# A change to a kernel

A Trainium2 kernel in raw Bass. Each change is traced through the code before it is run; then its result is given, and at the end why.

## The inputs

From the reference program:

~~~python
kernel_name = 'mk_adaln_ffn_d1_seqx_r4_6805c0'
~~~

The reference program's inputs, by name, type and shape:

~~~text
x: float32 [128, 64, 1024]
itok_B_78_3631: int32 [128]
L0_cond_log_dt: float32 [64]
L0_cond_C: float32 [64, 64, 2]
L0_cond_log_A_real: float32 [64, 64]
L0_cond_A_imag: float32 [64, 64]
L0_cond_D: float32 [64]
L0_ffn_router_weight: float32 [64, 1024]
L0_ffn_router_bias: float32 [64]
L0_ffn_expert_bias: float32 [64, 1024]
~~~

## The kernel

This version passes the check below. Parts that the changes do not touch are left out, as marked.

~~~python
from contextlib import ExitStack
import numpy as np
import concourse.bass as bass
from concourse import mybir
F32 = mybir.dt.float32
F32R = mybir.dt.float32r
# ... lines 7 to 12 stand in the diff
NC = L // P
HALF = NC // 2
G = H // 2
UNROLL = 4
HB = 2 * UNROLL
NI, NA = 64, L // 64
NJ = NI + 2 * NA
ROW = P + L
ROUND = 1.5 * 2.0 ** 23
# ... lines 22 to 27 left out
def inverse_two_pi_parts():
    x = 1.0 / (2.0 * np.pi)
    c1 = np.round(x * 2 ** 14) / 2 ** 14
    c2 = np.round((x - c1) * 2 ** 26) / 2 ** 26
    return float(c1), float(c2), float(x - c1 - c2)
def build(nc, x, x_rev, lens, modes, d_skip, router, router_bias, expert_bias, steps, offsets, l_index,
          identity, out):
    ctx = ExitStack()
    with ctx:
        def sb(name, shape, dt=F32):
            return ctx.enter_context(nc.sbuf_tensor(name, shape, dt))
        def ps(name, shape):
# ... lines 40 to 54 stand in the diff
        len_f = sb("len_f", [P, B])
        l_idx = sb("l_idx", [P, NC])
        rwt = sb("rwt", [P, NC, E])
        rbias = sb("rbias", [P, 1])
        ebt = sb("ebt", [P, L])
        ebt_hi = sb("ebt_hi", [P, L], F32R)
        ebt_lo = sb("ebt_lo", [P, L], F32R)
# ... lines 62 to 68 stand in the diff
        escore = sb("escore", [P, 2, E])
        esum = sb("esum", [P, 2])
        rsum = sb("rsum", [P, 2])
        dropped = sb("dropped", [P, 2, E])
        kept = sb("kept", [P, 2, E])
        weight2 = sb("weight2", [P, 2, 2, E])
        weight_t = sb("weight_t", [P, 2 * B], F32R)
        md = sb("md", [P, 5, H])
        dsk = sb("dsk", [1, H])
        st = sb("st", [P, NJ])
        off = sb("off", [P, NJ])
        cx = sb("cx", [P, 24, H])
        qx = sb("qx", [P, 6, H])
        cb_hi = sb("cb_hi", [P, H], F32R)
        ci = sb("ci", [P, 2, H], I32)
        turn_hi = sb("turn_hi", [P, H])
        turn_lo = sb("turn_lo", [P, H])
        decay = sb("decay", [P, H])
        coef_own = sb("coef_own", [P, H])
        coef_oth = sb("coef_oth", [P, H])
        ph = sb("ph", [P, HB, NJ])
        ph_int = sb("ph_int", [P, HB, NJ])
        ph_lo = sb("ph_lo", [P, HB, NJ])
        dec = sb("dec", [P, HB, NI + NA])
        sn = sb("sn", [P, HB, NJ])
        ex = sb("ex", [P, HB, NI + NA])
        w_own = sb("w_own", [P, HB, NA])
# ... lines 96 to 103 stand in the diff
        bias_p = ps("bias_p", [P, 2, 2, 2 * B])
        logit_p = bank_t[:, 0:256]
        weight_p = bank_t[:, 256:512]
# ... lines 107 to 117 stand in the diff
        steps_loaded = sem("steps_loaded")
        consts_loaded = sem("consts_loaded")
        zeros_made = sem("zeros_made")
        pad_written = sem("pad_written")
        filter_written = sem("filter_written")
        const_step = sem("const_step")
        const_hi = sem("const_hi")
        mask_ready = sem("mask_ready")
# ... lines 126 to 129 left out
        head_dve = sem("head_dve")
        head_act = sem("head_act")
        tab_pool = sem("tab_pool")
        tab_dve = sem("tab_dve")
# ... lines 134 to 142 stand in the diff
        z_half = sem("z_half")
# ... lines 144 to 150 stand in the diff
        drop_done = sem("drop_done")
        kept_step = sem("kept_step")
# ... lines 153 to 156 left out
        expert_hi_ready = sem("expert_hi_ready")
        expert_lo_ready = sem("expert_lo_ready")
# ... lines 159 to 161 left out
        mixed = sem("mixed")
        final = sem("final")
        last_final = sem("last_final")
        block = ctx.enter_context(nc.Block())
        def run(eng, group, last):
            for g in range(UNROLL):
                group(g, 0, g)
            with eng.Fori(1, G // UNROLL - 1, 1) as it:
                for k in range(UNROLL):
                    group(it * UNROLL + k, it, k)
            for g in range(G - UNROLL, last):
                group(g, g // UNROLL, g % UNROLL)
        def bias_in(g, half):
            if isinstance(g, int) and g >= G - 2 and half == 1:
                return y[g % 2][:, :, :].rearrange("p (t q j) b -> p t q (j b)", t=2, q=2)
            return bias_p[:, :, :, :]
        def there(g):
            return 0 <= g < G if isinstance(g, int) else True
# ... lines 180 to 188 stand in the diff
            sp.dma_start(rwt[:, :, :], router).then_inc(consts_loaded, 16)
            sp.dma_start(rbias[:, :], router_bias).then_inc(consts_loaded, 16)
            sp.dma_start(ebt[:, :], expert_bias).then_inc(consts_loaded, 16)
            sp.dma_start(ident[:, :], identity).then_inc(consts_loaded, 16)
            sp.dma_start(us[1][:, :, :, :], x_rev[1]).then_inc(u_loaded[1], 16)
# ... lines 194 to 242 stand in the diff
            nc.gpsimd.memset(ones[:, :].bitcast(F32), 1.0).then_inc(zeros_made, 1)
            def tables(nb, c0=0, c1=HB, done=tab_pool):
                n = c1 - c0
                hs = slice(c0, c1) if isinstance(nb, int) and nb == 0 else bass.ts(nb, HB)
                if not (isinstance(nb, int) and nb == 0):
                    pool.wait_ge(tab_dve, 10 * nb)
                def along_steps(a, width=NJ):
                    return a[:, hs].unsqueeze(2).broadcast_to([P, n, width])
                def for_channels(a, width=NJ):
                    return a[:, 0:width].unsqueeze(1).broadcast_to([P, n, width])
                nc.gpsimd.tensor_tensor(ph[:, c0:c1, :], along_steps(turn_hi), for_channels(st), ALU.mult)\
                  .then_inc(done, 1)
                nc.gpsimd.tensor_tensor(ph_lo[:, c0:c1, :], along_steps(turn_lo), for_channels(st), ALU.mult)\
                  .then_inc(done, 1)
                pool.wait_ge(done, 4 * nb + 1)
                nc.gpsimd.tensor_tensor(ph[:, c0:c1, :], ph[:, c0:c1, :], for_channels(off), ALU.add)\
# ... lines 259 to 274 stand in the diff
                nc.gpsimd.tensor_tensor(o, a, b, op).then_inc(quotient_step, 1)
            pool.wait_ge(modes_loaded, 16)
# ... lines 277 to 284 left out
            step(5, q[2], q[2], q[3], ALU.subtract)
            step(6, q[4], c_im, are, ALU.mult)
            step(7, q[5], c_re, aim, ALU.mult)
            step(8, q[4], q[4], q[5], ALU.add)
# ... lines 289 to 311 stand in the diff
                act.wait_ge(u_loaded[k % 2], 32 * it + 16 * (k // 2) + 16)
                if not (isinstance(g, int) and g < 2):
                    act.wait_ge(conv_half, 4 * g - 4)
# ... lines 315 to 336 stand in the diff
            act.wait_ge(const_hi, 3)
            nc.scalar.activation(cx[:, 10, :], cx[:, 9, :], ACT.Sin, scale=TWO_PI).then_inc(const_hi, 1)
            nc.scalar.activation(cx[:, 11, :], cx[:, 9, :], ACT.Sin, scale=TWO_PI / 2).then_inc(const_hi, 1)
            act.wait_ge(head_pool, 4)
            nc.scalar.activation(ex[:, 0:2, :], dec[:, 0:2, :], ACT.Exp).then_inc(head_act, 1)
# ... lines 342 to 381 stand in the diff
                        ins = nc.scalar.activation(escore[:, j, :], token[:, j, :], ACT.Exp,
                                                   bias=neg_max[:, j:j + 1], accum_out=esum[:, j:j + 1])
# ... lines 384 to 389 stand in the diff
            steps_done = [0]
            def link(ins, behind=0):
                steps_done[0] += 1
                ins.then_inc(const_step, 1)
# ... lines 394 to 396 left out
            def ts(o, a, s1, s2, op0, op1, behind=0):
                link(nc.vector.tensor_scalar(o, a, s1, s2, op0, op1), behind)
            def stt(o, a, s, b, op0, op1, behind=0):
                link(nc.vector.scalar_tensor_tensor(o, a, s, b, op0, op1), behind)
            steady = (tab_pool, tab_dve, tab_act)
            head = (head_pool, head_dve, head_act)
            def reduce_phases(nb, c0, c1, from_pool, done, from_act, steps):
                t, whole, low = (a[:, c0:c1, :] for a in (ph, ph_int, ph_lo))
                for n in steps:
                    if n == 0:
                        dve.wait_ge(from_pool, 4 * nb + 3)
                    else:
                        dve.wait_ge(done, 10 * nb + n)
                    if n in (0, 3):
                        ins = nc.vector.tensor_scalar(whole, t, ROUND, ROUND, ALU.add, ALU.subtract)
                    elif n in (1, 4):
                        ins = nc.vector.tensor_tensor(t, t, whole, ALU.subtract)
                    else:
                        ins = nc.vector.tensor_tensor(t, t, low, ALU.add)
                    ins.then_inc(done, 1)
            def make_tables(nb, c0, c1, from_pool, done, from_act):
                n = c1 - c0
                hs = slice(c0, c1) if isinstance(nb, int) and nb == 0 else bass.ts(nb, HB)
                dve.wait_ge(from_act, 2 * nb + 2)
                if not (isinstance(nb, int) and nb == 0):
                    dve.wait_ge(filter_mm, UNROLL * nb)
                nc.vector.tensor_tensor(tab_v[:, c0:c1, :], sn[:, c0:c1, 0:NI], ex[:, c0:c1, 0:NI], ALU.mult)\
                  .then_inc(done, 1)
                nc.vector.tensor_tensor(w_own[:, c0:c1, :], sn[:, c0:c1, NI:NI + NA],
                                        coef_own[:, hs].unsqueeze(2).broadcast_to([P, n, NA]), ALU.mult)\
                  .then_inc(done, 1)
                nc.vector.tensor_tensor(w_oth[:, c0:c1, :], sn[:, c0:c1, NI + NA:NJ],
                                        coef_oth[:, hs].unsqueeze(2).broadcast_to([P, n, NA]), ALU.mult)\
                  .then_inc(done, 1)
                dve.wait_ge(done, 10 * nb + 8)
                nc.vector.tensor_tensor(w_own[:, c0:c1, :], w_own[:, c0:c1, :], w_oth[:, c0:c1, :], ALU.add)\
                  .then_inc(done, 1)
                dve.wait_ge(done, 10 * nb + 9)
# ... lines 435 to 460 left out
            dve.sem_inc(exps_ready, 1)
            tt(c[0], aim, dt, ALU.mult)
            dve.sem_inc(const_hi, 1)
            stt(decay[:, :], are, -1.0, dt, ALU.mult, ALU.mult)
            c1, c2, c3 = inverse_two_pi_parts()
# ... lines 466 to 482 left out
            ts(c[5], bh, c2, None, ALU.mult, ALU.bypass)
            tt(c[3], c[3], c[5], ALU.add, behind=1)
            stt(q, q, EXP_SERIES[2], rest, ALU.add, ALU.mult, behind=1)
            ts(turn_hi[:, :], c[3], ROUND18, ROUND18, ALU.add, ALU.subtract, behind=1)
            stt(q, q, EXP_SERIES[3], rest, ALU.add, ALU.mult, behind=1)
            tt(c[2], c[2], turn_hi[:, :], ALU.subtract, behind=1)
# ... lines 489 to 497 left out
            dve.sem_inc(turns_ready, 1)
            tt(c[8], turn_hi[:, :], turn_lo[:, :], ALU.add, behind=1)
            stt(c[18], two_k, -1.0, c[18], ALU.add, ALU.add, behind=1)
            ts(c[7], c[8], ROUND, ROUND, ALU.add, ALU.subtract)
            tt(c[9], c[8], c[7], ALU.subtract)
            dve.sem_inc(const_hi, 1)
# ... lines 504 to 507 left out
            reduce_phases(0, 0, 2, *head, steps=(0,))
# ... lines 509 to 511 left out
            reduce_phases(0, 0, 2, *head, steps=(1,))
            tt(c[20], c[19], c[17], ALU.mult, behind=1)
            reduce_phases(0, 0, 2, *head, steps=(2,))
            tt(c[5], c[6], c[21], ALU.mult, behind=1)
            reduce_phases(0, 0, 2, *head, steps=(3,))
            tt(c[20], c[20], c[18], ALU.add, behind=1)
            reduce_phases(0, 0, 2, *head, steps=(4,))
# ... lines 519 to 521 left out
            tt(coef_own[0:N, :], cx[0:N, 3, :], cx[0:N, 5, :], ALU.add, behind=1)
            stt(coef_own[N:P, :], cx[N:P, 3, :], -1.0, cx[N:P, 5, :], ALU.mult, ALU.subtract, behind=1)
# ... lines 524 to 531 stand in the diff
                                        u_hi[k % 2][:, :, :, :].bitcast(F32), ALU.subtract)\
                  .then_inc(u_lo_ready, 1)
# ... lines 534 to 550 stand in the diff
                nc.vector.tensor_scalar(neg_max[:, :], top8[:, :, 0], -1.0, None, ALU.mult, ALU.bypass)\
                  .then_inc(max_step, 1)
                for j in range(2):
# ... lines 554 to 559 stand in the diff
                nc.vector.scalar_tensor_tensor(kept[:, :, :], dropped[:, :, :], LOWEST, escore[:, :, :],
                                               ALU.is_equal, ALU.mult).then_inc(kept_step, 1)
                dve.wait_ge(kept_step, 2 * g + 2)
                if not (isinstance(g, int) and g == 0):
                    dve.wait_ge(weight_mm, g)
                nc.vector.tensor_tensor(weight2[:, :, :, :], kept[:, :, :].unsqueeze(2).broadcast_to([P, 2, 2, E]),
                                        rsum[:, :].unsqueeze(2).unsqueeze(3).broadcast_to([P, 2, 2, E]), ALU.mult)\
                  .then_inc(weights_ready, 1)
            def low_weights(g):
                dve.wait_ge(weight_hi_ready, g + 1)
                nc.vector.tensor_tensor(weight_t[E:P, :], weight_p[E:P, :], weight_t[E:P, :].bitcast(F32),
                                        ALU.subtract).then_inc(weight_t_ready, 1)
            def scale(g, k, half):
                dve.wait_ge(wsum_mm, g + 1)
                zv = zs[k % 4][:, half * HALF:(half + 1) * HALF, :, :].rearrange("p c j b -> p c (j b)")
                nc.vector.tensor_tensor(zv, zv, wsum_p.unsqueeze(1).broadcast_to([P, HALF, 2 * B]), ALU.mult)\
                  .then_inc(scaled, 1)
            def mix(g, k, half):
                cs = slice(half * HALF, (half + 1) * HALF)
                dve.wait_ge(scaled, 2 * g + half + 1)
                dve.wait_ge(bias_mm, 2 * g + half + 1)
                zv = zs[k % 4][:, cs, :, :].rearrange("p (q t) j b -> p q t (j b)", t=2)
                nc.vector.tensor_tensor(zv, zv, bias_in(g, half).rearrange("p t q n -> p q t n"), ALU.add)\
# ... lines 583 to 657 stand in the diff
        def _(pe):
            def filters_of(g, it, k):
                if isinstance(g, int) and g == 0:
                    pe.wait_ge(head_dve, 10)
                else:
                    pe.wait_ge(tab_dve, 10 * (it + k // UNROLL) + 10)
                    pe.wait_ge(k_copied, g)
                if not (isinstance(g, int) and g < 4):
                    pe.wait_ge(scaled, 2 * g - 6)
                for j in range(2):
                    hb = 2 * (k % UNROLL) + j
                    ins = nc.tensor.matmul(filter_p[:, j * NI:(j + 1) * NI], tab_w[:, hb, :], tab_v[:, hb, :],
                                           start=True, stop=True)
# ... lines 671 to 696 stand in the diff
                        ins = nc.tensor.matmul(logit_p[odd * E:(odd + 1) * E, :], rwt[:, 2 * q + odd, :],
                                               zs[k % 4][:, 2 * q + odd, :, :], start=(q == 0),
                                               stop=(q == NC // 2 - 1))
                ins.then_inc(logits_mm, 1)
            def tokens(g):
                pe.wait_ge(logit_t_ready, g + 1)
                for j in range(2):
                    ins = nc.tensor.transpose(token_p[:, j * P:(j + 1) * P], logit_t[:, j * B:(j + 1) * B],
                                              ident[:, :])
                ins.then_inc(token_mm, 1)
            def weights(g):
                pe.wait_ge(weights_ready, g + 1)
                if not (isinstance(g, int) and g == 0):
                    pe.wait_ge(weight_t_ready, g)
                for j in range(2):
                    ins = nc.tensor.transpose(weight_p[:, j * B:(j + 1) * B],
                                              weight2[:, j, :, :].rearrange("p t e -> p (t e)"), ident[:, :])
                ins.then_inc(weight_mm, 1)
            def weight_sums(g):
                if not (isinstance(g, int) and g == 0):
                    pe.wait_ge(scaled, 2 * g)
                pe.wait_ge(k_copied, min(g + 4, G) if isinstance(g, int) else g + 4)
                pe.wait_ge(weight_t_ready, g + 1)
                nc.tensor.matmul(wsum_p, ones[:, :], weight_t[:, :], start=True, stop=True)\
                  .then_inc(wsum_mm, 1)
            def bias(g, half):
                if isinstance(g, int) and g == 0 and half == 0:
                    pe.wait_ge(expert_lo_ready, 1)
                if isinstance(g, int) and g >= G - 2 and half == 1:
                    pe.wait_ge(z_half, 4 * G)
                elif not (isinstance(g, int) and g == 0 and half == 0):
                    pe.wait_ge(mixed, 2 * g + half)
                for q in range(2):
                    for odd in range(2):
                        cols = bass.ts(4 * half + 2 * q + odd, P)
                        nc.tensor.matmul(bias_in(g, half)[:, odd, q, :], ebt_hi[:, cols], weight_t[:, :],
                                         start=True, stop=False)
                        ins = nc.tensor.matmul(bias_in(g, half)[:, odd, q, :], ebt_lo[:, cols], weight_t[:, :],
# ... lines 735 to 750 stand in the diff
                    tokens(g - 1)
                if there(g - 2):
                    bias(g - 2, 1)
                convolve(g, it, k, 1, 0)
                if there(g + 2):
                    filters_of(g + 2, it, k + 2)
                convolve(g, it, k, 1, 1)
# ... lines 758 to 767 stand in the diff
            bias(G - 1, 0)
            bias(G - 1, 1)
def kernel(x, itok_B_78_3631, L0_cond_log_dt, L0_cond_C, L0_cond_log_A_real, L0_cond_A_imag, L0_cond_D,
# ... lines 771 to 780 left out
    modes = np.stack([np.broadcast_to(log_dt, (P, H)), twice(log_a), twice(a_im), twice(c_in[:, :, 0]),
                      twice(c_in[:, :, 1])], axis=1)
    steps = np.concatenate([np.arange(NI), NI * np.arange(NA), NI * np.arange(NA)])
    cosine_first = np.repeat([0.25, 0.0], N)[:, None]
    offsets = np.concatenate([np.broadcast_to(cosine_first, (P, NI + NA)),
                              np.broadcast_to(0.25 - cosine_first, (P, NA))], axis=1)
    by_group = x.reshape(B, G, 2, NC, P).transpose(1, 4, 3, 2, 0)
    sent = {
        "x": by_group.reshape(G, P, 2 * L),
        "x_rev": by_group[:, ::-1].reshape(G, P, 2 * L),
        "lens": np.broadcast_to(length, (P, B)),
        "modes": modes,
        "d_skip": d.reshape(1, H),
        "router": rw.reshape(E, NC, P).transpose(2, 1, 0),
        "router_bias": np.concatenate([rb, np.zeros(E, rb.dtype)]).reshape(P, 1),
        "expert_bias": np.concatenate([eb, eb], axis=0),
        "steps": np.broadcast_to(steps, (P, NJ)).astype(f32),
        "offsets": offsets.astype(f32),
        "l_index": (np.arange(P)[:, None] + P * np.arange(NC)[None, :]).astype(f32),
# ... lines 800 to 803 left out
    aps = {name: nc.dram_tensor(f"in_{name}", a.shape, mybir.dt.from_np(a.dtype), kind="ExternalInput").ap()
           for name, a in sent.items()}
    out = nc.dram_tensor("out_dram", (G, P, 2 * L), F32, kind="ExternalOutput").ap()
# ... lines 807 to 809 left out
    return got.reshape(G, P, NC, 2, B).transpose(4, 0, 3, 2, 1).reshape(B, H, L)
~~~

## The check

Each version is built for the chip and then run in the instruction-level simulator with its race detector on. The run must end, and the outputs must be finite and agree with the reference within bounds. A version can fail by a data race, a semaphore race, a deadlock, NaN or inf, wrong values, a read of memory that it has not written, or a refusal by the build. The simulator fills memory that was never written with NaN and refuses most reads of bytes that still belong to an earlier tile.

## Change 1, to the kernel above

~~~diff
--- before.py
+++ after.py
@@ -7,6 +7,7 @@
 I32 = mybir.dt.int32
 ALU = mybir.AluOpType
 ACT = mybir.ActivationFunctionType
+AXIS = mybir.AxisListType
 P = 128
 B, H, L = 128, 64, 1024
 N, E, TOP = 64, 64, 8
@@ -40,15 +41,12 @@
             return ctx.enter_context(nc.psum_tensor(name, shape, F32))
         def sem(name):
             return ctx.enter_context(nc.semaphore(name))
-        filters = nc.dram_tensor("filters", [H, ROW], F32, kind="Internal").ap()
-        toeplitz = bass.AP(filters.tensor, filters.offset + 1, [[ROW, H], [1, P], [1, L]])
-        xs = [sb(f"xs{i}", [P, NC, 2, B]) for i in range(2)]
+        filters = nc.dram_tensor("filters", [H * 2, ROW], F32, kind="Internal").ap()
+        toeplitz = bass.AP(filters.tensor, filters.offset + 1, [[2 * ROW, H], [1, P], [ROW, 2], [1, L]])
         us = [sb(f"us{i}", [P, NC, 2, B]) for i in range(2)]
         u_hi = [sb(f"u_hi{i}", [P, NC, 2, B], F32R) for i in range(2)]
         u_lo = [sb(f"u_lo{i}", [P, NC, 2, B], F32R) for i in range(2)]
-        toe = [sb(f"toe{i}", [P, L]) for i in range(4)]
-        toe_hi = [sb(f"toe_hi{i}", [P, L], F32R) for i in range(2)]
-        toe_lo = [sb(f"toe_lo{i}", [P, L], F32R) for i in range(2)]
+        toe = [sb(f"toe{i}", [P, 2, L], F32R) for i in range(4)]
         zs = [sb(f"zs{i}", [P, NC, 2, B]) for i in range(4)]
         mask = sb("mask", [P, NC, B])
         len_i = sb("len_i", [P, B], I32)
@@ -62,7 +60,6 @@
         ident = sb("ident", [P, P])
         ones = sb("ones", [P, P], F32R)
         logit_t = sb("logit_t", [P, 2 * B])
-        halves = sb("halves", [P, 2, 2, E])
         token = sb("token", [P, 2, E])
         top8 = sb("top8", [P, 2, TOP])
         neg_max = sb("neg_max", [P, 2])
@@ -96,8 +93,9 @@
         w_oth = sb("w_oth", [P, HB, NA])
         tab_v = sb("tab_v", [P, HB, NI])
         tab_w = sb("tab_w", [P, HB, NA])
-        k_sb = sb("k_sb", [NA, 2, NI])
-        zeros = sb("zeros", [H, P])
+        k_full = sb("k_full", [NA, 2, NI])
+        k_parts = sb("k_parts", [NA, 2, 2, NI], F32R)
+        zeros = sb("zeros", [H * 2, P])
         y = [ps(f"y{i}", [P, NC, B]) for i in range(2)]
         bank_t = ps("bank_t", [P, 512])
         bank_s = ps("bank_s", [P, 512])
@@ -107,11 +105,10 @@
         token_p = bank_t[:, 0:256]
         wsum_p = bank_s[:, 0:256]
         filter_p = bank_s[0:NA, 256:384]
-        x_loaded = [sem(f"x_loaded{i}") for i in range(2)]
+        x_added = [sem(f"x_added{i}") for i in range(2)]
+        x_last_loaded = sem("x_last_loaded")
         u_loaded = [sem(f"u_loaded{i}") for i in range(2)]
         first_loaded = sem("first_loaded")
-        first_hi_ready = sem("first_hi_ready")
-        first_lo_ready = sem("first_lo_ready")
         toe_loaded = [sem(f"toe_loaded{i}") for i in range(4)]
         out_stored = [sem(f"out_stored{i}") for i in range(4)]
         modes_loaded = sem("modes_loaded")
@@ -134,9 +131,9 @@
         tab_act = sem("tab_act")
         filter_mm = sem("filter_mm")
         k_copied = sem("k_copied")
-        k_full = sem("k_full")
-        toe_hi_ready = sem("toe_hi_ready")
-        toe_lo_ready = sem("toe_lo_ready")
+        k_skipped = sem("k_skipped")
+        k_hi_ready = sem("k_hi_ready")
+        k_lo_ready = sem("k_lo_ready")
         u_hi_ready = sem("u_hi_ready")
         u_lo_ready = sem("u_lo_ready")
         conv_half = sem("conv_half")
@@ -144,7 +141,6 @@
         logits_mm = sem("logits_mm")
         logit_t_ready = sem("logit_t_ready")
         token_mm = sem("token_mm")
-        halves_ready = sem("halves_ready")
         token_ready = sem("token_ready")
         max_step = sem("max_step")
         exp_done = sem("exp_done")
@@ -180,9 +176,9 @@
         @block.sync
         def _(sp):
             sp.dma_start(md[:, :, :], modes).then_inc(modes_loaded, 16)
-            sp.dma_start(us[0][:, :, :, :], x_rev[0]).then_inc(u_loaded[0], 16)
             sp.dma_start(st[:, :], steps).then_inc(steps_loaded, 16)
             sp.dma_start(off[:, :], offsets).then_inc(steps_loaded, 16)
+            sp.dma_start(us[0][:, :, :, :], x_rev[0]).then_inc(u_loaded[0], 16)
             sp.dma_start(dsk[:, :], d_skip).then_inc(steps_loaded, 16)
             sp.dma_start(len_i[:, :], lens).then_inc(consts_loaded, 16)
             sp.dma_start(l_idx[:, :], l_index).then_inc(consts_loaded, 16)
@@ -194,49 +190,47 @@
             sp.wait_ge(zeros_made, 1)
             sp.dma_start(filters[:, 0:P], zeros[:, :]).then_inc(pad_written, 16)
             def write_filter(g):
-                sp.wait_ge(k_full, g + 1)
-                sp.dma_start(filters[bass.ts(g, 2), P:ROW].rearrange("s (a i) -> a s i", a=NA), k_sb[:, :, :])\
-                  .then_inc(filter_written, 16)
+                sp.wait_ge(k_lo_ready, g + 1)
+                sp.dma_start(filters[bass.ts(g, 4), P:ROW].rearrange("r (a i) -> a r i", a=NA),
+                             k_parts[:, :, :, :].bitcast(F32).rearrange("a s t i -> a (s t) i")).then_inc(filter_written, 16)
             def load_toeplitz(g, k):
+                sp.wait_ge(filter_written, 16 * g + 16)
                 for j in range(2):
                     slot = (2 * k + j) % 4
                     if not (isinstance(g, int) and g < 2):
-                        sp.wait_ge(toe_lo_ready, 2 * g + j - 3)
-                    if j == 0:
-                        sp.wait_ge(filter_written, 16 * g + 16)
-                    sp.dma_start(toe[slot][:, :], toeplitz[2 * g + j]).then_inc(toe_loaded[slot], 16)
+                        sp.wait_ge(conv_half, 4 * g - 6 + 2 * j)
+                    sp.dma_start(toe[slot][:, :, :].bitcast(F32), toeplitz[2 * g + j]).then_inc(toe_loaded[slot], 16)
             sp.wait_ge(pad_written, 16)
             write_filter(0)
             sp.wait_ge(filter_written, 16)
             for half in range(2):
                 cols = slice(half * L // 2, (half + 1) * L // 2)
-                sp.dma_start(toe[0][:, cols], toeplitz[0][:, cols])\
+                sp.dma_start(toe[0][:, :, cols].bitcast(F32), toeplitz[0][:, :, cols])\
                   .then_inc(toe_loaded[0] if half else first_loaded, 16)
-            sp.dma_start(toe[1][:, :], toeplitz[1]).then_inc(toe_loaded[1], 16)
-            write_filter(1)
+            sp.dma_start(toe[1][:, :, :].bitcast(F32), toeplitz[1]).then_inc(toe_loaded[1], 16)
             def group(g, it, k):
                 if there(g + 2):
                     sp.wait_ge(u_lo_ready, g + 1)
                     sp.dma_start(us[k % 2][:, :, :, :], x_rev[g + 2]).then_inc(u_loaded[k % 2], 16)
+                elif isinstance(g, int) and g == G - 2:
+                    sp.wait_ge(u_lo_ready, G - 1)
+                    sp.dma_start(us[0][:, :, :, :], x[G - 1]).then_inc(x_last_loaded, 16)
                 if there(g + 1):
+                    write_filter(g + 1)
                     load_toeplitz(g + 1, k + 1)
-                if there(g - 2):
-                    for half in range(2):
-                        if half == 1 and not there(g - 1):
-                            sp.wait_ge(last_final, 1)
-                        else:
-                            sp.wait_ge(final, 2 * g - 3 + half)
-                        cs = slice(half * HALF, (half + 1) * HALF)
-                        sp.dma_start(out[g - 2].rearrange("p (c n) -> p c n", c=NC)[:, cs, :],
-                                     zs[(k - 2) % 4][:, cs, :, :].rearrange("p c j b -> p c (j b)"))\
-                          .then_inc(out_stored[(k - 2) % 4], 16)
-                if there(g):
-                    sp.dma_start(xs[k % 2][:, :, :, :], x[g]).then_inc(x_loaded[k % 2], 16)
-                if there(g + 2):
-                    write_filter(g + 2)
+                if there(g - 3):
+                    sp.wait_ge(x_added[(k - 3) % 2], 32 * it + 16 * ((k - 3) // 2) + 16)
+                    sp.dma_start(out[g - 3], zs[(k - 3) % 4][:, :, :, :].rearrange("p c j b -> p (c j b)"))\
+                      .then_inc(out_stored[(k - 3) % 4], 16)
             run(sp, group, G + 2)
+            for half in range(2):
+                sp.wait_ge(last_final if half else final, 1)
+                cs = slice(half * HALF, (half + 1) * HALF)
+                sp.dma_start(out[G - 1].rearrange("p (c n) -> p c n", c=NC)[:, cs, :],
+                             zs[(G - 1) % 4][:, cs, :, :].rearrange("p c j b -> p c (j b)"))\
+                  .then_inc(out_stored[(G - 1) % 4], 16)
             for i in range(4):
-                sp.wait_ge(out_stored[i], 32 * (G // 4))
+                sp.wait_ge(out_stored[i], 16 * (G // 4) + (16 if i == (G - 1) % 4 else 0))
         @block.gpsimd
         def _(pool):
             nc.gpsimd.memset(zeros[:, :], 0.0).then_inc(zeros_made, 1)
@@ -259,16 +253,10 @@
                   .then_inc(done, 1)
                 nc.gpsimd.tensor_tensor(dec[:, c0:c1, :], along_steps(decay, NI + NA), for_channels(st, NI + NA),
                                         ALU.mult).then_inc(done, 1)
-            def residual(g, it, k, half):
-                cs = slice(half * HALF, (half + 1) * HALF)
-                pool.wait_ge(x_loaded[k % 2], 32 * it + 16 * (k // 2) + 16)
-                pool.wait_ge(mixed, 2 * g + half + 1)
-                nc.gpsimd.tensor_tensor(zs[k % 4][:, cs, :, :], zs[k % 4][:, cs, :, :], xs[k % 2][:, cs, :, :],
-                                        ALU.add).then_inc(final, 1)
-            def split_toeplitz(g, k, j):
-                pool.wait_ge(toe_hi_ready, 2 * g + j + 1)
-                nc.gpsimd.tensor_tensor(toe_lo[j][:, :], toe[(2 * k + j) % 4][:, :], toe_hi[j][:, :].bitcast(F32),
-                                        ALU.subtract).then_inc(toe_lo_ready, 1)
+            def add_x(g, k):
+                pool.wait_ge(mixed, 2 * g + 2)
+                nc.gpsimd.dma_start(zs[k % 4][:, :, :, :].rearrange("p c j b -> p (c j b)"), x[g], accum_op=ALU.add)\
+                  .then_inc(x_added[k % 2], 16)
             def step(n, o, a, b, op):
                 if n:
                     pool.wait_ge(quotient_step, n)
@@ -289,23 +277,19 @@
             pool.wait_ge(turns_ready, 1)
             pool.wait_ge(steps_loaded, 48)
             tables(0, 0, 2, head_pool)
+            pool.wait_ge(head_dve, 10)
             tables(0, 2, HB)
-            pool.wait_ge(u_hi_ready, 1)
-            nc.gpsimd.tensor_tensor(u_lo[0][:, :, :, :], us[0][:, :, :, :], u_hi[0][:, :, :, :].bitcast(F32),
-                                    ALU.subtract).then_inc(u_lo_ready, 1)
-            pool.wait_ge(toe_lo_ready, 1)
             def group(g, it, k):
-                if there(g):
-                    split_toeplitz(g, k, 1)
-                if there(g - 2):
-                    residual(g - 2, it, k - 2, 0)
-                if there(g + 1):
-                    split_toeplitz(g + 1, k + 1, 0)
-                if there(g - 2) and there(g - 1):
-                    residual(g - 2, it, k - 2, 1)
                 if k == 0 and there(g + UNROLL):
                     tables(it + 1)
-            run(pool, group, G + 2)
+                if there(g - 2):
+                    add_x(g - 2, k - 2)
+            run(pool, group, G + 1)
+            cs = slice(0, HALF)
+            pool.wait_ge(x_last_loaded, 16)
+            pool.wait_ge(mixed, 2 * G - 1)
+            nc.gpsimd.tensor_tensor(zs[(G - 1) % 4][:, cs, :, :], zs[(G - 1) % 4][:, cs, :, :], us[0][:, cs, :, :],
+                                    ALU.add).then_inc(final, 1)
         @block.scalar
         def _(act):
             def split(g, it, k):
@@ -315,22 +299,21 @@
                 nc.scalar.activation(u_hi[k % 2][:, :, :, :], us[k % 2][:, :, :, :], ACT.Copy)\
                   .then_inc(u_hi_ready, 1)
             def tables(nb, c0=0, c1=HB):
+                act.wait_ge(tab_pool, 4 * nb + 4)
+                nc.scalar.activation(ex[:, c0:c1, :], dec[:, c0:c1, :], ACT.Exp).then_inc(tab_act, 1)
                 act.wait_ge(tab_dve, 10 * nb + 5)
                 nc.scalar.activation(sn[:, c0:c1, :], ph[:, c0:c1, :], ACT.Sin, scale=TWO_PI).then_inc(tab_act, 1)
-                act.wait_ge(tab_pool, 4 * nb + 4)
-                nc.scalar.activation(ex[:, c0:c1, :], dec[:, c0:c1, :], ACT.Exp).then_inc(tab_act, 1)
             def take_filter(g):
+                act.wait_ge(filter_mm, g + 1)
+                if not (isinstance(g, int) and g == 0):
+                    act.wait_ge(k_lo_ready, g)
+                nc.scalar.activation(k_full[:, :, :].rearrange("a j i -> a (j i)"), filter_p, ACT.Copy)\
+                  .then_inc(k_copied, 1)
+            def round_filter(g):
+                act.wait_ge(k_skipped, g + 1)
                 if not (isinstance(g, int) and g == 0):
                     act.wait_ge(filter_written, 16 * g)
-                act.wait_ge(filter_mm, g + 1)
-                nc.scalar.activation(k_sb[:, :, :].rearrange("a j i -> a (j i)"), filter_p, ACT.Copy)\
-                  .then_inc(k_copied, 1)
-            def split_toeplitz(g, it, k, j):
-                slot = (2 * k + j) % 4
-                act.wait_ge(toe_loaded[slot], 32 * it + 16 * ((2 * k + j) // 4) + 16)
-                if not (isinstance(g, int) and g == 0):
-                    act.wait_ge(conv_half, 4 * g + 2 * j - 2)
-                nc.scalar.activation(toe_hi[j][:, :], toe[slot][:, :], ACT.Copy).then_inc(toe_hi_ready, 1)
+                nc.scalar.activation(k_parts[:, :, 0, :], k_full[:, :, :], ACT.Copy).then_inc(k_hi_ready, 1)
             act.wait_ge(const_hi, 1)
             nc.scalar.activation(cb_hi[:, :], cx[:, 0, :], ACT.Copy).then_inc(const_hi, 1)
             split(0, 0, 0)
@@ -342,40 +325,26 @@
             act.wait_ge(head_dve, 5)
             nc.scalar.activation(sn[:, 0:2, :], ph[:, 0:2, :], ACT.Sin, scale=TWO_PI).then_inc(head_act, 1)
             take_filter(0)
-            tables(0, 2)
+            round_filter(0)
             act.wait_ge(consts_loaded, 96)
             nc.scalar.activation(ebt_hi[:, :], ebt[:, :], ACT.Copy).then_inc(expert_hi_ready, 1)
-            for half in range(2):
-                cols = slice(half * L // 2, (half + 1) * L // 2)
-                act.wait_ge(toe_loaded[0] if half else first_loaded, 16)
-                nc.scalar.activation(toe_hi[0][:, cols], toe[0][:, cols], ACT.Copy).then_inc(first_hi_ready, 1)
-            act.wait_ge(first_hi_ready, 2)
-            act.sem_inc(toe_hi_ready, 1)
+            tables(0, 2)
             take_filter(1)
+            round_filter(1)
             def group(g, it, k):
                 if there(g - 2):
                     act.wait_ge(weight_mm, g - 1)
                     if not (isinstance(g, int) and g == 2):
                         act.wait_ge(bias_mm, 2 * (g - 2))
                     nc.scalar.activation(weight_t[:, :], weight_p, ACT.Copy).then_inc(weight_hi_ready, 1)
-                if there(g):
-                    split_toeplitz(g, it, k, 1)
+                if there(g + 1):
+                    split(g + 1, it, k + 1)
                 if there(g - 1):
                     act.wait_ge(logits_mm, g)
                     nc.scalar.activation(logit_t[:, :], logit_p, ACT.Identity, bias=rbias[:, 0:1])\
                       .then_inc(logit_t_ready, 1)
-                if there(g + 1):
-                    split(g + 1, it, k + 1)
                 if k == 2 and there(g + UNROLL - k):
                     tables(it + 1)
-                if there(g - 1):
-                    act.wait_ge(token_mm, g)
-                    if not (isinstance(g, int) and g == 1):
-                        act.wait_ge(token_ready, g - 1)
-                    nc.scalar.activation(halves[:, :, :, :].rearrange("p j t e -> p (j t e)"), token_p, ACT.Copy)\
-                      .then_inc(halves_ready, 1)
-                if there(g + 1):
-                    split_toeplitz(g + 1, it, k + 1, 0)
                 if there(g - 1):
                     act.wait_ge(max_step, 3 * g)
                     for j in range(2):
@@ -384,6 +353,7 @@
                     ins.then_inc(exp_done, 1)
                 if there(g + 2):
                     take_filter(g + 2)
+                    round_filter(g + 2)
             run(act, group, G + 2)
         @block.vector
         def _(dve):
@@ -524,8 +494,12 @@
             tt(coef_oth[:, :], c[8], c[7], ALU.subtract)
             def add_skip(g):
                 dve.wait_ge(k_copied, g + 1)
-                nc.vector.tensor_tensor(k_sb[0:1, :, 0], k_sb[0:1, :, 0], dsk[0:1, bass.ts(g, 2)], ALU.add)\
-                  .then_inc(k_full, 1)
+                nc.vector.tensor_tensor(k_full[0:1, :, 0], k_full[0:1, :, 0], dsk[0:1, bass.ts(g, 2)], ALU.add)\
+                  .then_inc(k_skipped, 1)
+            def split_filter(g):
+                dve.wait_ge(k_hi_ready, g + 1)
+                nc.vector.tensor_tensor(k_parts[:, :, 1, :], k_full[:, :, :], k_parts[:, :, 0, :].bitcast(F32),
+                                        ALU.subtract).then_inc(k_lo_ready, 1)
             def split(g, k):
                 dve.wait_ge(u_hi_ready, g + 1)
                 nc.vector.tensor_tensor(u_lo[k % 2][:, :, :, :], us[k % 2][:, :, :, :],
@@ -534,17 +508,18 @@
             def masked(g, it, k, j, half):
                 cs = slice(half * HALF, (half + 1) * HALF)
                 if j == 0 and half == 0 and not (isinstance(g, int) and g < 4):
-                    dve.wait_ge(out_stored[k], 32 * it)
+                    dve.wait_ge(out_stored[k], 16 * it)
                 dve.wait_ge(conv_half, 4 * g + 2 * j + half + 1)
                 nc.vector.tensor_tensor(zs[k][:, cs, j, :], y[j][:, cs, :], mask[:, cs, :], ALU.mult)\
                   .then_inc(z_half, 1)
             def add_logits(g):
-                dve.wait_ge(halves_ready, g + 1)
+                dve.wait_ge(token_mm, g + 1)
                 if not (isinstance(g, int) and g == 0):
                     dve.wait_ge(exp_done, g)
-                nc.vector.tensor_tensor(token[:, :, :], halves[:, :, 0, :], halves[:, :, 1, :], ALU.add)\
-                  .then_inc(token_ready, 1)
-            def softmax(g):
+                nc.vector.tensor_reduce(token[:, :, :], token_p.rearrange("p (j t e) -> p j e t", j=2, t=2), AXIS.X,
+                                        ALU.add).then_inc(token_ready, 1)
+            def top(g):
+                dve.wait_ge(token_ready, g + 1)
                 for j in range(2):
                     nc.vector.max(top8[:, j, :], token[:, j, :]).then_inc(max_step, 1)
                 dve.wait_ge(max_step, 3 * g + 2)
@@ -554,6 +529,7 @@
                     ins = nc.vector.match_replace(out=dropped[:, j, :], in_to_replace=top8[:, j, :],
                                                   in_values=token[:, j, :], imm_value=LOWEST)
                 ins.then_inc(drop_done, 1)
+            def weigh(g):
                 dve.wait_ge(exp_done, g + 1)
                 nc.vector.reciprocal(rsum[:, :], esum[:, :]).then_inc(kept_step, 1)
                 dve.wait_ge(drop_done, g + 1)
@@ -583,75 +559,72 @@
                   .then_inc(mixed, 1)
             def last_residual():
                 cs = slice(HALF, NC)
-                dve.wait_ge(x_loaded[(G - 1) % 2], 16 * (G // 2))
+                dve.wait_ge(x_last_loaded, 16)
                 dve.wait_ge(mixed, 2 * G)
                 nc.vector.tensor_tensor(zs[(G - 1) % 4][:, cs, :, :], zs[(G - 1) % 4][:, cs, :, :],
-                                        xs[(G - 1) % 2][:, cs, :, :], ALU.add).then_inc(last_final, 1)
+                                        us[0][:, cs, :, :], ALU.add).then_inc(last_final, 1)
             make_tables(0, 0, 2, *head)
-            reduce_phases(0, 2, HB, *steady, steps=(0, 1))
             add_skip(0)
-            reduce_phases(0, 2, HB, *steady, steps=(2, 3, 4))
+            split_filter(0)
+            split(0, 0)
+            reduce_phases(0, 2, HB, *steady, steps=(0, 1, 2, 3, 4))
             dve.wait_ge(consts_loaded, 96)
             nc.vector.tensor_copy(len_f[:, :], len_i[:, :]).then_inc(mask_ready, 1)
             dve.wait_ge(mask_ready, 1)
             for cc in range(NC):
                 nc.vector.tensor_scalar(mask[:, cc, :], len_f[:, :], l_idx[:, cc:cc + 1], None, ALU.is_gt,
                                         ALU.bypass).then_inc(mask_ready, 1)
+            dve.wait_ge(mask_ready, 1 + NC)
             make_tables(0, 2, HB, *steady)
-            for half in range(2):
-                cols = slice(half * L // 2, (half + 1) * L // 2)
-                dve.wait_ge(first_hi_ready, half + 1)
-                nc.vector.tensor_tensor(toe_lo[0][:, cols], toe[0][:, cols], toe_hi[0][:, cols].bitcast(F32),
-                                        ALU.subtract).then_inc(first_lo_ready, 1)
-            dve.wait_ge(first_lo_ready, 2)
-            dve.sem_inc(toe_lo_ready, 1)
-            dve.wait_ge(mask_ready, 1 + NC)
-            dve.wait_ge(expert_hi_ready, 1)
-            nc.vector.tensor_tensor(ebt_lo[:, :], ebt[:, :], ebt_hi[:, :].bitcast(F32), ALU.subtract)\
-              .then_inc(expert_lo_ready, 1)
-            add_skip(1)
             def group(g, it, k):
                 tables_next = there(g + UNROLL - k)
                 if there(g - 2):
                     low_weights(g - 2)
+                if isinstance(g, int) and g == 0:
+                    add_skip(1)
                 masked(g, it, k, 0, 0)
+                if there(g + 1):
+                    split(g + 1, k + 1)
+                if there(g + 1):
+                    split_filter(g + 1)
+                if isinstance(g, int) and g == 0:
+                    dve.wait_ge(expert_hi_ready, 1)
+                    nc.vector.tensor_tensor(ebt_lo[:, :], ebt[:, :], ebt_hi[:, :].bitcast(F32), ALU.subtract)\
+                      .then_inc(expert_lo_ready, 1)
                 if there(g - 2):
                     scale(g - 2, k - 2, 0)
+                    mix(g - 2, k - 2, 0)
                     scale(g - 2, k - 2, 1)
-                    mix(g - 2, k - 2, 0)
-                if tables_next and k == 1:
-                    reduce_phases(it + 1, 0, HB, *steady, steps=(0, 1))
-                if there(g + 1):
-                    split(g + 1, k + 1)
-                masked(g, it, k, 0, 1)
                 if tables_next and k == 2:
                     make_tables(it + 1, 0, HB, *steady)
+                masked(g, it, k, 0, 1)
                 if there(g - 1):
                     add_logits(g - 1)
-                    dve.wait_ge(token_ready, g)
+                    top(g - 1)
                 if there(g - 2):
                     mix(g - 2, k - 2, 1)
                 if there(g - 1):
-                    softmax(g - 1)
-                if tables_next and k == 1:
-                    reduce_phases(it + 1, 0, HB, *steady, steps=(2, 3, 4))
+                    weigh(g - 1)
                 masked(g, it, k, 1, 0)
                 if there(g + 2):
                     add_skip(g + 2)
+                if tables_next and k == 0:
+                    reduce_phases(it + 1, 0, HB, *steady, steps=(0, 1))
+                if tables_next and k == 1:
+                    reduce_phases(it + 1, 0, HB, *steady, steps=(2, 3, 4))
                 masked(g, it, k, 1, 1)
             run(dve, group, G)
             low_weights(G - 2)
             scale(G - 2, UNROLL - 2, 0)
+            mix(G - 2, UNROLL - 2, 0)
+            add_logits(G - 1)
+            top(G - 1)
             scale(G - 2, UNROLL - 2, 1)
-            add_logits(G - 1)
-            dve.wait_ge(token_ready, G)
-            softmax(G - 1)
-            mix(G - 2, UNROLL - 2, 0)
+            weigh(G - 1)
+            mix(G - 2, UNROLL - 2, 1)
             low_weights(G - 1)
-            mix(G - 2, UNROLL - 2, 1)
             for half in range(2):
                 scale(G - 1, UNROLL - 1, half)
-            for half in range(2):
                 mix(G - 1, UNROLL - 1, half)
             last_residual()
         @block.tensor
@@ -671,26 +644,27 @@
                 ins.then_inc(filter_mm, 1)
             def convolve(g, it, k, j, half):
                 first = HALF * half
-                if isinstance(g, int) and g == 0 and j == 0:
-                    pe.wait_ge(first_lo_ready, half + 1)
-                elif half == 0:
-                    pe.wait_ge(toe_lo_ready, 2 * g + j + 1)
+                slot = (2 * k + j) % 4
+                if isinstance(g, int) and g == 0 and j == 0 and half == 0:
+                    pe.wait_ge(first_loaded, 16)
+                elif half == 0 or (isinstance(g, int) and g == 0):
+                    pe.wait_ge(toe_loaded[slot], 32 * it + 16 * (k // 2) + 16)
                 if half == 0 and j == 0:
                     pe.wait_ge(u_lo_ready, g + 1)
                 if not (isinstance(g, int) and g == 0):
                     pe.wait_ge(z_half, 4 * g + 2 * j + half - 3)
-                parts = ((toe_hi[j], u_hi[k % 2]), (toe_hi[j], u_lo[k % 2]), (toe_lo[j], u_hi[k % 2]))
+                parts = ((0, u_hi[k % 2]), (0, u_lo[k % 2]), (1, u_hi[k % 2]))
                 work = [(0, 0)] + [(d, p) for d in range(1, first + HALF) for p in range(3)] + [(0, 1), (0, 2)]
                 for n, (d, p) in enumerate(work):
-                    tile, u = parts[p]
+                    part, u = parts[p]
                     lo, hi = max(first, d), first + HALF
-                    ins = nc.tensor.matmul(y[j][:, lo:hi, :], tile[:, d * P:(d + 1) * P],
+                    ins = nc.tensor.matmul(y[j][:, lo:hi, :], toe[slot][:, part, d * P:(d + 1) * P],
                                            u[:, lo - d:hi - d, j, :], start=(n == 0), stop=(n == len(work) - 1))
                 ins.then_inc(conv_half, 1)
             def logits(g, k):
                 pe.wait_ge(z_half, 4 * g + 4)
                 if not (isinstance(g, int) and g == 0):
-                    pe.wait_ge(halves_ready, g)
+                    pe.wait_ge(token_ready, g)
                     pe.wait_ge(weight_t_ready, g)
                 for q in range(NC // 2):
                     for odd in range(2):
@@ -735,16 +709,16 @@
                                                start=False, stop=True)
                 ins.then_inc(bias_mm, 1)
             filters_of(0, 0, 0)
-            filters_of(1, 0, 1)
             pe.wait_ge(consts_loaded, 96)
             pe.wait_ge(zeros_made, 2)
             def group(g, it, k):
                 convolve(g, it, k, 0, 0)
-                if there(g - 2):
-                    weight_sums(g - 2)
+                if isinstance(g, int) and g == 0:
+                    filters_of(1, 0, 1)
                 if there(g - 1):
                     logits(g - 1, k - 1)
                 if there(g - 2):
+                    weight_sums(g - 2)
                     bias(g - 2, 0)
                 convolve(g, it, k, 0, 1)
                 if there(g - 1):
@@ -758,10 +732,10 @@
                 if there(g - 1):
                     weights(g - 1)
             run(pe, group, G)
+            logits(G - 1, UNROLL - 1)
             weight_sums(G - 2)
-            logits(G - 1, UNROLL - 1)
+            bias(G - 2, 0)
             tokens(G - 1)
-            bias(G - 2, 0)
             bias(G - 2, 1)
             weights(G - 1)
             weight_sums(G - 1)
~~~

### Trace

1. Hunks in order.
- Names: `AXIS` added.
- Buffers: `filters` gets 2H rows and `toeplitz` 4 dims; `xs`, `toe_hi`, `toe_lo`, `halves` go; `toe` becomes 4 × [P,2,L] F32R; `k_sb` becomes `k_full` and `k_parts`; `zeros` gets 128 rows.
- Semaphores: `x_added[2]`, `x_last_loaded`, `k_skipped`, `k_hi_ready`, `k_lo_ready` replace the Toeplitz, `x_loaded` and halves ones.
- SP: filters written as hi/lo rows, loads gated by `conv_half`, outputs stored whole at `g - 3`, the last in two halves.
- Pool: `add_x` is an accumulating DMA; Toeplitz splitting goes; one last half-add stays.
- ACT: `take_filter` plus `round_filter`; exp before sine.
- DVE: `split_filter`; `tensor_reduce` on `token_p`; `softmax` cut into `top` and `weigh`; reordering.
- PE: `toe` read directly; `filters_of(1)`, `logits`, `weight_sums` and `bias` move.

2. Space and shapes. Per partition `xs` frees 16 KiB and the hi/lo tiles 16 KiB; `toe` adds 16 KiB. The total shrinks. `toeplitz` reaches 1+127+1023 = 1151 in a 1152-element row. `bass.ts(g, 4)` covers rows 4g..4g+3, which is (s t). The last is 124..127 of 128. Fits.

3. Filter chain. Who writes `k_full` before each read? `take_filter(g)` waits `k_lo_ready, g`, DVE adds the skip after `k_copied, g + 1`, `round_filter` waits `k_skipped, g + 1`, and `split_filter` waits `k_hi_ready, g + 1`. Can `k_parts` be overwritten during its store? `act.wait_ge(filter_written, 16 * g)` protects the high part and, through `k_hi_ready`, the low part. For g=1 that is 16, incremented by `write_filter(0)` in the SP prologue. Closed.

4. Toeplitz slots. Group g+1 reloads slots last read by g-1. `load_toeplitz(g+1)` waits `4*(g+1)-6+2*j` = 4g-2+2j, exactly both halves of `convolve(g-1, j)`. For group 2: 2 and 4. PE reads after `toe_loaded` = 32it+16(k//2)+16; group 6 (it 1, k 2) waits 64, its slot's fourth load. Group 0 half 0 uses columns 0..511, covered by `first_loaded`; half 1 waits `toe_loaded[0]` ≥ 16. Closed.

5. Input splitting. DVE `split(g+1)` waits `u_hi_ready, g + 2`; ACT's split waits `conv_half` 4g, so group g-1 has stopped reading both u buffers. `split(0, 0)` replaces Pool's removed one and supplies `u_lo_ready` = 1. The last x goes into `us[0]` at g=30 after `u_lo_ready` ≥ 31, after its last reader. Closed.

6. Startup deadlock? PE `convolve(0,0)` needs `first_loaded` and `u_lo_ready` 1, both reached from the head tables. PE then issues `filters_of(1)`, needing `tab_dve` 10 from `make_tables(0, 2, HB)` before DVE's loop. ACT takes filter 1, and `add_skip(1)` opens DVE group 0. ACT's `round_filter(1)` then releases `split_filter(1)`. No cycle.

7. Middle group g=6. ACT `round_filter(7)` in group 5 waits `filter_written` 112, from `write_filter(6)` in SP group 5, which needs `split_filter(6)` in DVE group 5, ahead of any ACT-group-6 need. PE `logits(5)` needs `weight_t_ready` 5 from `low_weights(4)` at DVE's group start, fed by ACT's group start. `bias(4,0)` precedes `convolve(6,0,1)`, so `mix(4,0)` before `masked(6,0,1)` can be met. Closed.

8. Tables. At k=0 DVE waits on Pool's `tables(it+1)`, issued ahead of `add_x`. ACT waits `tab_dve` 10nb+5, supplied by k=1. `make_tables` at k=2 waits `filter_mm` 4(it+1), reached in PE group k=1. Exp first: `tab_pool` 4nb+4 follows Pool's wait on `tab_dve` 10nb, so `ex` is already consumed. Closed.

9. PSUM `bank_t`. DVE now reads `token_p`. `logits(g)` waits `token_ready, g` and `weight_t_ready, g`; `tokens` waits for ACT's logit read; `weights` waits `weights_ready`, after the reduce. VectorE may read PSUM; one PSUM input. In `bank_s`, `filters_of(g+2)` waits `scaled` 2g-2, both scales of g-2, and `weight_sums(g)` waits `k_copied` through g+3. No two engines meet.

10. Softmax buffers. `add_logits(g)` waits `exp_done, g`, and `weigh` waits `drop_done` and `kept_step` before finishing, so `token`, `top8`, `neg_max` and `dropped` are free. ACT's next `escore` write needs the following `top`, after `weigh` has waited `kept_step`. Closed.

11. `add_x`. The accumulate is on Pool, where the Trainium skill puts accumulating DMAs, and follows `mixed` 2g+2. SP stores after `x_added`, and `masked(g+4)` waits `out_stored[k]` = 16it, so `zs` accesses have an order if `x_added` means what SP assumes. The final counts are 128 for three slots and 144 for slot 3: seven whole stores plus two halves. Closed on arithmetic.

12. Can two DMAs be in flight on one `x_added`? The Trainium skill's DMA page warns that completions of a later DMA can fill the count for an earlier one, because 16 engines finish independently. Steady state: `add_x(g+2)` waits `mixed(g+2)`, produced in DVE group g+4 after `masked(g+4,0,0)`. That waits for g's store, which waits for g's add. For 27 and 29, `mix(29,1)` is in group 31, after `masked(31)` waited for store 27. Ordered.

13. Last pair, 28 and 30, both on `x_added[0]`. `add_x(30)` is issued at Pool g=32 after `mixed` ≥ 62, from `mix(G - 2, ..., 1)` in DVE's epilogue. No `masked(32)` exists. Does another path carry completion of 28? `masked(31)` waits only store 27; `bias(30,1)` waits `z_half` 128, reaching back to `convolve(31)` and SP's group-30 Toeplitz load. SP first waits for 28 in group 31: `32*7 + 16*0 + 16` = 240. Nothing returns from there to Pool, DVE, PE or ACT before `add_x(30)`.

14. So before that wait, `x_added[0]` can hold 224 plus part of 28 plus part of 30. Sixteen mixed increments meet 240 while 28 has not landed, and SP could store `zs[0]` early. Pool program order does not close it: completion order across DMA engines is not promised. Timing makes it unlikely to show as values, since a full group lies between the two, but no semaphore orders it.

15. Remainder. Pool's final half-add waits `x_last_loaded` and `mixed` 63; DVE's touches the other half. `final` and `last_final` each have one increment. PE's epilogue closes: `logits(31)` needs `weight_t_ready` 31 from the first DVE epilogue line, and `weights(31)` follows `weigh(31)`.

16. Forecast: everything but the tail closes by wait values. The one unordered place is the 240 wait on `x_added[0]`, which increments of `add_x(28)` and `add_x(30)` can jointly meet. A detector that follows semaphore order should report a semaphore race there; one that treats a Pool queue's DMAs as completing in order would let it pass, so the forecast is not certain.

Verdict before the run: it fails with a semaphore race (chance of passing: 45 in 100).

### Result

The version failed with a semaphore race.

~~~text
SemaphoreRace: Pool (I-525) increments semaphore 100:x_added0 from 240 to 256 and is not ordered after SP (I-378)'s wait for it >= 240, which can be met by Pool (I-521) (incremented it to 240) and also by this update: on hardware the wait may pass after either.
~~~

## Trying a fix

Step 14 found this fault. Pool's I-521 is `add_x(28)`, raising `x_added0` to 240, and I-525 is `add_x(30)`, raising it to 256. SP's I-378 waits for 240 with both possibly in flight. Each `zs` slot needs its own semaphore.

~~~diff
--- before.py
+++ after.py
@@ -106,5 +106,5 @@
         wsum_p = bank_s[:, 0:256]
         filter_p = bank_s[0:NA, 256:384]
-        x_added = [sem(f"x_added{i}") for i in range(2)]
+        x_added = [sem(f"x_added{i}") for i in range(4)]
         x_last_loaded = sem("x_last_loaded")
         u_loaded = [sem(f"u_loaded{i}") for i in range(2)]
@@ -220,5 +220,5 @@
                     load_toeplitz(g + 1, k + 1)
                 if there(g - 3):
-                    sp.wait_ge(x_added[(k - 3) % 2], 32 * it + 16 * ((k - 3) // 2) + 16)
+                    sp.wait_ge(x_added[(k - 3) % 4], 16 * it + 16 * ((k - 3) // 4) + 16)
                     sp.dma_start(out[g - 3], zs[(k - 3) % 4][:, :, :, :].rearrange("p c j b -> p (c j b)"))\
                       .then_inc(out_stored[(k - 3) % 4], 16)
@@ -257,5 +257,5 @@
                 pool.wait_ge(mixed, 2 * g + 2)
                 nc.gpsimd.dma_start(zs[k % 4][:, :, :, :].rearrange("p c j b -> p (c j b)"), x[g], accum_op=ALU.add)\
-                  .then_inc(x_added[k % 2], 16)
+                  .then_inc(x_added[k % 4], 16)
             def step(n, o, a, b, op):
                 if n:
~~~

Groups 28 and 30 now count on slots 0 and 2. Within a slot, `add_x(g + 4)` follows `masked(g + 4)`, hence the store of g and SP's wait. Group 28 waits for 128 on slot 0; for k below 3 the floor term is -16, which matches. Two more semaphores are used. A second fault behind the first, in the last groups, is the remaining risk, and it looks small. Chance of passing: 90 in 100.

The patched version passed the check.

The pass confirms that with four `x_added` semaphores the check finds no race and no second fault in the last groups; nothing was run on a chip. It cures the fault and keeps the accumulating DMA, for two more semaphores. "Each `zs` slot needs its own semaphore" is too strong: a Pool wait for 240 on `x_added[0]` before `add_x(30)` would also order the two adds, at the price of their overlap.

## Why change 1 failed

An increment that a wait did not count is safe when it comes after the wait, or after the increments that the wait counted. Before the tail, `masked(g + 4)` gave the first: its wait on `out_stored[k]` put `add_x(g + 2)` behind SP's wait for g. In the epilogue no `masked(32)` does so.

On a chip. The Trainium skill's DMA page says that two DMAs in flight on one semaphore can fill a count before the earlier has landed, so `zs[0]` could be stored without all of x. Not run on a chip; the timing needed is narrow.

The trace in hindsight. The forecast was right to expect a semaphore race, though it left 45 in 100 for a pass. Steps 12 and 13 decided it and hold: step 12 shows the order up to `add_x(29)`, which follows `masked(31)` and its wait of 112 for the store of 27, and step 13 finds that order missing for the last even pair. The first run settles step 16's doubt: the checker does not take Pool's queue as ordering these completions.

To carry over. When DMAs in a loop share semaphores by slot, check the last trips too: a wait that kept two of them apart in the steady state may have no counterpart in the epilogue, so that both can meet one consumer's wait.
